# Front phase: when the scalar queue loads the wrap rows of the quad ring, and the waits around the ring's unit loads

A Trainium2 kernel in raw Bass, reviewed for correctness before it was run.

## The reference

~~~python
import numpy as np
import jax
import jax.numpy as jnp
def _softmax(x, axis=-1):
    return jax.nn.softmax(x, axis=axis)
def _gelu(x):
    return jax.nn.gelu(x, approximate=True)
def _silu(x):
    return jax.nn.silu(x)
def _sigmoid(x):
    return jax.nn.sigmoid(x)
def _layernorm(x, axis=-1, eps=1e-05):
    m = jnp.mean(x, axis=axis, keepdims=True)
    v = jnp.var(x, axis=axis, keepdims=True)
    return (x - m) / jnp.sqrt(v + eps)
def _scatter_add(tgt, idx, src, axis=0):
    return tgt.at[idx].add(src)
def _segment_sum(src, seg, n):
    return jax.ops.segment_sum(src, seg, n)
kernel_name = 'mk_gnn_resnorm_d2_gnn_r8_f4b518'
def setup_inputs(seed: int=0):
    np.random.seed(seed)
    _w = jnp.asarray
    def _rec_inputs():
        import jax
        import jax.numpy as jnp
        _gk = jax.random.key(seed)
        x = -1.686e-05 + 1 * jax.random.normal(jax.random.fold_in(_gk, 1), (6250, 160), jnp.float32)
        src = jax.random.randint(jax.random.fold_in(_gk, 2), (100000,), 0, 6250, jnp.int32)
        dst = jax.random.randint(jax.random.fold_in(_gk, 3), (100000,), 0, 6250, jnp.int32)
        _o = jnp.argsort(dst, stable=True)
        src = src[_o]
        dst = dst[_o]
        edge_attr_10 = jax.random.uniform(jax.random.fold_in(_gk, 12), (100000, 10), jnp.float32, 0.0, 1)
        edge_attr_32 = 0.000196303 + 1.00016 * jax.random.normal(jax.random.fold_in(_gk, 13), (100000, 32), jnp.float32)
        edge_attr_4 = -0.000107899 + 1.00008 * jax.random.normal(jax.random.fold_in(_gk, 14), (100000, 4), jnp.float32)
        node_vec1 = -0.00915711 + 0.999674 * jax.random.normal(jax.random.fold_in(_gk, 16), (6250, 1), jnp.float32)
        return (x, src, dst, edge_attr_10, edge_attr_32, edge_attr_4, node_vec1)
    x, src, dst, edge_attr_10, edge_attr_32, edge_attr_4, node_vec1 = _rec_inputs()
    def _L0_gnn_setup():
        import jax, jax.numpy as jnp
        import numpy as np
        MUL0_N, MUL1_N = (64, 32)
        MUL0_E, MUL1_E = (8, 8)
        MUL0_H, MUL1_H = (64, 32)
        N_NODES, N_EDGES = (6250, 100000)
        D_NODE = MUL0_N + 3 * MUL1_N
        D_EDGE = MUL0_E + 3 * MUL1_E
        D_HID = MUL0_H + 3 * MUL1_H
        def _split(x, mul0, mul1):
            s = x[..., :mul0]
            v = x[..., mul0:].reshape(x.shape[0], mul1, 3)
            return (s, v)
        def fctp_messages(x, e, W1, W2, W3, W4):
            xs, xv = _split(x, MUL0_N, MUL1_N)
            es, ev = _split(e, MUL0_E, MUL1_E)
            inv_sqrt2 = 1.0 / np.sqrt(2.0)
            s1 = jnp.einsum('ea,eb,abc->ec', xs, es, W1) * (1.0 / np.sqrt(MUL0_N * MUL0_E))
            s2 = jnp.einsum('eai,ebi,abc->ec', xv, ev, W2) * (1.0 / (np.sqrt(3.0) * np.sqrt(MUL1_N * MUL1_E)))
            out_s = (s1 + s2) * inv_sqrt2
            v1 = jnp.einsum('ea,ebi,abc->eci', xs, ev, W3) * (1.0 / np.sqrt(MUL0_N * MUL1_E))
            v2 = jnp.einsum('eai,eb,abc->eci', xv, es, W4) * (1.0 / np.sqrt(MUL1_N * MUL0_E))
            out_v = (v1 + v2) * inv_sqrt2
            return jnp.concatenate([out_s, out_v.reshape(out_v.shape[0], -1)], axis=-1)
        key = jax.random.key(seed)
        ks = jax.random.split(key, 12)
        node_features = jax.random.normal(ks[0], (N_NODES, D_NODE), dtype=jnp.float32)
        edge_index = jax.random.randint(ks[1], (2, N_EDGES), 0, N_NODES, dtype=jnp.int64)
        edge_attr_tensor = jax.random.normal(ks[2], (N_EDGES, D_EDGE), dtype=jnp.float32)
        node_attr_scalar_raw = jax.random.normal(ks[3], (N_NODES, 1), dtype=jnp.float32)
        W1 = jax.random.normal(ks[4], (MUL0_N, MUL0_E, MUL0_H), dtype=jnp.float32)
        W2 = jax.random.normal(ks[5], (MUL1_N, MUL1_E, MUL0_H), dtype=jnp.float32)
        W3 = jax.random.normal(ks[6], (MUL0_N, MUL1_E, MUL1_H), dtype=jnp.float32)
        W4 = jax.random.normal(ks[7], (MUL1_N, MUL0_E, MUL1_H), dtype=jnp.float32)
        Wm = jax.random.normal(ks[8], (D_HID, D_HID), dtype=jnp.float32) / np.sqrt(D_HID)
        bm = jnp.zeros((D_HID,), dtype=jnp.float32)
        Wu = jax.random.normal(ks[9], (D_NODE + D_HID, D_NODE), dtype=jnp.float32) / np.sqrt(D_NODE + D_HID)
        bu = jnp.zeros((D_NODE,), dtype=jnp.float32)
        return {'node_features': node_features, 'edge_index': edge_index, 'edge_attr_tensor': edge_attr_tensor, 'node_attr_scalar_raw': node_attr_scalar_raw, 'W1': W1, 'W2': W2, 'W3': W3, 'W4': W4, 'Wm': Wm, 'bm': bm, 'Wu': Wu, 'bu': bu}
    _L0_gnn_all = _L0_gnn_setup()
    _L0_gnn_in = {k: v for k, v in _L0_gnn_all.items() if k in ('W1', 'W2', 'W3', 'W4', 'Wm', 'bm', 'Wu', 'bu')}
    del _L0_gnn_all
    def _L1_gnn_setup():
        import jax, jax.numpy as jnp
        import numpy as np
        N_NODES = 6250
        N_EDGES = 100000
        MUL0, MUL1 = (64, 32)
        N_BASIS, N_RADIAL = (10, 100)
        W_NUMEL = 192
        NUM_NEIGHBORS = 16.0
        INV_SQRT3 = np.float32(1.0 / np.sqrt(3.0))
        RELU_GAIN = np.float32(np.sqrt(2.0))
        FAN_L2 = np.float32(np.sqrt(MUL0 + MUL1))
        def _fctp_scalar_attr(x0, x1, a, W0, W1):
            o0 = x0 @ W0 * a * (1.0 / np.sqrt(W0.shape[0]))
            o1 = jnp.einsum('nud,uw->nwd', x1, W1) * a[..., None] * (1.0 / np.sqrt(W1.shape[0]))
            return (o0, o1)
        key = jax.random.key(seed)
        ks = jax.random.split(key, 16)
        return {'node_input': jax.random.normal(ks[0], (N_NODES, MUL0 + 3 * MUL1), jnp.float32), 'node_attr': jnp.ones((N_NODES, 1), jnp.float32), 'edge_attr': jax.random.normal(ks[1], (N_EDGES, 4), jnp.float32), 'edge_length_embedded': jax.random.uniform(ks[2], (N_EDGES, N_BASIS), dtype=jnp.float32), 'W_si0': jax.random.normal(ks[3], (MUL0, MUL0), jnp.float32), 'W_si1': jax.random.normal(ks[4], (MUL1, MUL1), jnp.float32), 'W_l1_0': jax.random.normal(ks[5], (MUL0, MUL0), jnp.float32), 'W_l1_1': jax.random.normal(ks[6], (MUL1, MUL1), jnp.float32), 'W_l2_00': jax.random.normal(ks[7], (MUL0, MUL0), jnp.float32), 'W_l2_10': jax.random.normal(ks[8], (MUL1, MUL0), jnp.float32), 'W_l2_01': jax.random.normal(ks[9], (MUL0, MUL1), jnp.float32), 'W_l2_11': jax.random.normal(ks[10], (MUL1, MUL1), jnp.float32), 'W_fc1': jax.random.normal(ks[11], (N_BASIS, N_RADIAL), jnp.float32), 'W_fc2': jax.random.normal(ks[12], (N_RADIAL, W_NUMEL), jnp.float32), 'edge_src': jax.random.randint(ks[13], (N_EDGES,), 0, N_NODES), 'edge_dst': jax.random.randint(ks[14], (N_EDGES,), 0, N_NODES)}
    _L1_gnn_all = _L1_gnn_setup()
    _L1_gnn_in = {k: v for k, v in _L1_gnn_all.items() if k in ('W_si0', 'W_si1', 'W_l1_0', 'W_l1_1', 'W_l2_00', 'W_l2_10', 'W_l2_01', 'W_l2_11', 'W_fc1', 'W_fc2')}
    del _L1_gnn_all
    return {'x': x, 'src': src, 'dst': dst, 'edge_attr_10': edge_attr_10, 'edge_attr_32': edge_attr_32, 'edge_attr_4': edge_attr_4, 'node_vec1': node_vec1, 'L0_gnn_W1': _L0_gnn_in['W1'], 'L0_gnn_W2': _L0_gnn_in['W2'], 'L0_gnn_W3': _L0_gnn_in['W3'], 'L0_gnn_W4': _L0_gnn_in['W4'], 'L0_gnn_Wm': _L0_gnn_in['Wm'], 'L0_gnn_bm': _L0_gnn_in['bm'], 'L0_gnn_Wu': _L0_gnn_in['Wu'], 'L0_gnn_bu': _L0_gnn_in['bu'], 'L1_gnn_W_si0': _L1_gnn_in['W_si0'], 'L1_gnn_W_si1': _L1_gnn_in['W_si1'], 'L1_gnn_W_l1_0': _L1_gnn_in['W_l1_0'], 'L1_gnn_W_l1_1': _L1_gnn_in['W_l1_1'], 'L1_gnn_W_l2_00': _L1_gnn_in['W_l2_00'], 'L1_gnn_W_l2_10': _L1_gnn_in['W_l2_10'], 'L1_gnn_W_l2_01': _L1_gnn_in['W_l2_01'], 'L1_gnn_W_l2_11': _L1_gnn_in['W_l2_11'], 'L1_gnn_W_fc1': _L1_gnn_in['W_fc1'], 'L1_gnn_W_fc2': _L1_gnn_in['W_fc2']}
def reference(x, src, dst, edge_attr_10, edge_attr_32, edge_attr_4, node_vec1, L0_gnn_W1, L0_gnn_W2, L0_gnn_W3, L0_gnn_W4, L0_gnn_Wm, L0_gnn_bm, L0_gnn_Wu, L0_gnn_bu, L1_gnn_W_si0, L1_gnn_W_si1, L1_gnn_W_l1_0, L1_gnn_W_l1_1, L1_gnn_W_l2_00, L1_gnn_W_l2_10, L1_gnn_W_l2_01, L1_gnn_W_l2_11, L1_gnn_W_fc1, L1_gnn_W_fc2):
    import jax
    import jax.numpy as jnp
    def _L0_gnn_ref(node_features, edge_index, edge_attr_tensor, node_attr_scalar_raw, W1, W2, W3, W4, Wm, bm, Wu, bu):
        import jax, jax.numpy as jnp
        import numpy as np
        MUL0_N, MUL1_N = (64, 32)
        MUL0_E, MUL1_E = (8, 8)
        MUL0_H, MUL1_H = (64, 32)
        N_NODES, N_EDGES = (6250, 100000)
        D_NODE = MUL0_N + 3 * MUL1_N
        D_EDGE = MUL0_E + 3 * MUL1_E
        D_HID = MUL0_H + 3 * MUL1_H
        def _split(x, mul0, mul1):
            s = x[..., :mul0]
            v = x[..., mul0:].reshape(x.shape[0], mul1, 3)
            return (s, v)
        def fctp_messages(x, e, W1, W2, W3, W4):
            xs, xv = _split(x, MUL0_N, MUL1_N)
            es, ev = _split(e, MUL0_E, MUL1_E)
            inv_sqrt2 = 1.0 / np.sqrt(2.0)
            s1 = jnp.einsum('ea,eb,abc->ec', xs, es, W1) * (1.0 / np.sqrt(MUL0_N * MUL0_E))
            s2 = jnp.einsum('eai,ebi,abc->ec', xv, ev, W2) * (1.0 / (np.sqrt(3.0) * np.sqrt(MUL1_N * MUL1_E)))
            out_s = (s1 + s2) * inv_sqrt2
            v1 = jnp.einsum('ea,ebi,abc->eci', xs, ev, W3) * (1.0 / np.sqrt(MUL0_N * MUL1_E))
            v2 = jnp.einsum('eai,eb,abc->eci', xv, es, W4) * (1.0 / np.sqrt(MUL1_N * MUL0_E))
            out_v = (v1 + v2) * inv_sqrt2
            return jnp.concatenate([out_s, out_v.reshape(out_v.shape[0], -1)], axis=-1)
        row, col = (edge_index[0], edge_index[1])
        tp = fctp_messages(node_features[col], edge_attr_tensor, W1, W2, W3, W4)
        messages = tp @ Wm + bm
        agg = jax.ops.segment_sum(messages, row, num_segments=N_NODES)
        upd = jnp.concatenate([node_features, agg], axis=-1) @ Wu + bu
        return node_features + upd
    def _L1_gnn_ref(node_input, node_attr, edge_src, edge_dst, edge_attr, edge_length_embedded, W_si0, W_si1, W_l1_0, W_l1_1, W_l2_00, W_l2_10, W_l2_01, W_l2_11, W_fc1, W_fc2):
        import jax, jax.numpy as jnp
        import numpy as np
        N_NODES = 6250
        N_EDGES = 100000
        MUL0, MUL1 = (64, 32)
        N_BASIS, N_RADIAL = (10, 100)
        W_NUMEL = 192
        NUM_NEIGHBORS = 16.0
        INV_SQRT3 = np.float32(1.0 / np.sqrt(3.0))
        RELU_GAIN = np.float32(np.sqrt(2.0))
        FAN_L2 = np.float32(np.sqrt(MUL0 + MUL1))
        def _fctp_scalar_attr(x0, x1, a, W0, W1):
            o0 = x0 @ W0 * a * (1.0 / np.sqrt(W0.shape[0]))
            o1 = jnp.einsum('nud,uw->nwd', x1, W1) * a[..., None] * (1.0 / np.sqrt(W1.shape[0]))
            return (o0, o1)
        N = node_input.shape[0]
        x0 = node_input[:, :MUL0]
        x1 = node_input[:, MUL0:].reshape(N, MUL1, 3)
        a = node_attr
        h = jax.nn.relu(edge_length_embedded @ W_fc1 * (1.0 / np.sqrt(N_BASIS))) * RELU_GAIN
        w = h @ W_fc2 * (1.0 / np.sqrt(N_RADIAL))
        w0, w1, w2, w3 = (w[:, :64], w[:, 64:128], w[:, 128:160], w[:, 160:192])
        si0, si1 = _fctp_scalar_attr(x0, x1, a, W_si0, W_si1)
        l0, l1 = _fctp_scalar_attr(x0, x1, a, W_l1_0, W_l1_1)
        y0 = l0[edge_src]
        y1 = l1[edge_src]
        e0 = edge_attr[:, :1]
        e1 = edge_attr[:, 1:4]
        m0 = w0 * y0 * e0
        m1 = (w1 * y0)[:, :, None] * e1[:, None, :]
        m2 = (w2 * e0)[:, :, None] * y1
        m3 = w3 * jnp.einsum('eud,ed->eu', y1, e1) * INV_SQRT3
        inv = np.float32(1.0 / np.sqrt(NUM_NEIGHBORS))
        s0 = jax.ops.segment_sum(m0, edge_dst, num_segments=N) * inv
        s1 = jax.ops.segment_sum(m1, edge_dst, num_segments=N) * inv
        s2 = jax.ops.segment_sum(m2, edge_dst, num_segments=N) * inv
        s3 = jax.ops.segment_sum(m3, edge_dst, num_segments=N) * inv
        o0 = (s0 @ W_l2_00 + s3 @ W_l2_10) * a / FAN_L2
        o1 = (jnp.einsum('nud,uw->nwd', s1, W_l2_01) + jnp.einsum('nud,uw->nwd', s2, W_l2_11)) * a[..., None] / FAN_L2
        out0 = si0 + 0.5 * o0
        out1 = si1 + 0.5 * o1
        return jnp.concatenate([out0, out1.reshape(N, 3 * MUL1)], axis=1)
    edge_index = jnp.stack([src, dst])
    x = _layernorm(x + _L0_gnn_ref(x, edge_index, edge_attr_32, node_vec1, L0_gnn_W1, L0_gnn_W2, L0_gnn_W3, L0_gnn_W4, L0_gnn_Wm, L0_gnn_bm, L0_gnn_Wu, L0_gnn_bu), axis=-1)
    x = _layernorm(x + _L1_gnn_ref(x, node_vec1, src, dst, edge_attr_4, edge_attr_10, L1_gnn_W_si0, L1_gnn_W_si1, L1_gnn_W_l1_0, L1_gnn_W_l1_1, L1_gnn_W_l2_00, L1_gnn_W_l2_10, L1_gnn_W_l2_01, L1_gnn_W_l2_11, L1_gnn_W_fc1, L1_gnn_W_fc2), axis=-1)
    return x
_drawn_inputs = setup_inputs
def setup_inputs(seed=0):
    import zlib
    import numpy as np
    out = dict(_drawn_inputs(seed))
    spreads = {'L0_gnn_bm': (0.0, 0.1), 'L0_gnn_bu': (0.0, 0.28)}
    factors = {}
    for name, (base, spread) in spreads.items():
        noise = np.random.default_rng([zlib.crc32(name.encode()), seed]).standard_normal(out[name].shape)
        drawn = base * np.exp(spread * noise) if base else spread * noise
        out[name] = jnp.asarray(drawn.astype(out[name].dtype))
    for name, factor in factors.items():
        out[name] = (out[name] * factor).astype(out[name].dtype)
    return out
~~~

## The kernel before

This version passed the check below.

Parts that the change does not touch are left out, as marked.

~~~python
import math
from contextlib import ExitStack
import concourse.bass as bass
from concourse import mybir
F32 = mybir.dt.float32
I32 = mybir.dt.int32
BF16 = mybir.dt.bfloat16
ALU = mybir.AluOpType
ACT = mybir.ActivationFunctionType
AX = mybir.AxisListType
P = 128
NODES, EDGES = 6250, 100000
BLOCKS = 50
NODE_ROWS = BLOCKS * P
TILES = 784
PAD_NODE = NODES
CHUNK = 16
CHUNKS = TILES // CHUNK
BATCH = 4
BATCHES = TILES // BATCH
ENTRY = 6
FIELD = 8
PAIRS = TILES // 2
WINDOW = 4
SPAN = 40
FAST_BLOCKS = -(-NODES // P)
TPB = 4
BLOCK_EDGES = TPB * P
EDGE_BLOCKS = TILES // TPB
MEAN_NODES = 32
DRIFT = 50
SUB = 42
GROUP = 3 * SUB
GROUPS = -(-NODES // GROUP)
PART = 12
PARTS = NODES // GROUP // PART
TAIL = CHUNK * P
LAP = 3
LAP_NODES = LAP * GROUP
LAP_COLUMNS = 546
LAP_TAIL = LAP_COLUMNS - LAP_NODES
SUM_PARTS = 6
EDGE_PAIRS = -(-EDGES // (2 * P))
MSG = 320
TABLE_ROWS = NODE_ROWS + P
DUMP = NODE_ROWS
S, V, D = 64, 32, 160
ROWS = 18
SLOTS = ROWS * P
LEAST = 14 * P
NB = 32
GW = NB * D
MW = D + 1
RW = D + 2
UW = 384
COPIES = 4
EPS = 1e-5
# ... lines 58 to 72 left out
def unrolled(eng, tiles, unroll, *stages, at_body=None):
# ... lines 74 to 78 left out
    for step in range(tiles):
        if at_body and step % unroll == 0:
            at_body(step // unroll)
        for lead, fn in stages:
# ... lines 83 to 111 left out
def lap_ends(block):
    return block + 1 < EDGE_BLOCKS and lap_of(block + 1) > lap_of(block)
def build_program(nc, t, out):
    ctx = ExitStack()
    with ctx:
        def sb(name, shape, dt=F32, where=ctx):
            return where.enter_context(nc.sbuf_tensor(name, shape, dt))
        def ps(name, shape, where=ctx):
            return where.enter_context(nc.psum_tensor(name, shape, F32))
        def sem(name, where=ctx):
            return where.enter_context(nc.semaphore(name))
        def dram(name, shape):
            return nc.dram_tensor(name, shape, F32).ap()
# ... lines 125 to 132 left out
        v.length_parts = nc.dram_tensor("length_parts", (30, TILES * P + TAIL), BF16).ap()
        v.ring_places = nc.dram_tensor("ring_places", (1, BATCHES * ENTRY), I32).ap()
        v.near_rows = nc.dram_tensor("near_rows", (1, TILES * P), BF16).ap()
# ... lines 136 to 179 left out
def front_phase(nc, t, v):
    with ExitStack() as local:
        sb = lambda name, shape, dt=F32: v.sb(name, shape, dt, local)
        sem = lambda name: v.sem(name, local)
        TAIL_ROWS = SLOTS - LEAST
        LEAD = 3
        RANK_LEAD = 2
        CLEARED_AT_ONCE = 2
        CLEAR_PIECES = -(-FAST_BLOCKS // CLEARED_AT_ONCE)
        TAILS_CLEAR = CLEAR_PIECES + 4
        TILE_RING = 16
        SLOT_SETS = 4
        SET = 8
        SPREADS = 3
        IDS_LEAD = 6
        UNIT = NB // 2
        UNITS = 2 * FAST_BLOCKS
        RING = 5
        RING_QUADS = RING * UNIT
        WRAP = WINDOW - 1
# ... lines 200 to 258 left out
        features_spread = sem("features_spread")
        v.quads_in = quads_in = [sem(f"quads_in{n}") for n in range(RING)]
        v.ids_spread = ids_spread = sem("ids_spread")
        v.built = built = sem("built")
# ... lines 263 to 328 left out
        STARTS_AT = 6
        assert len(late_loads) <= CHUNKS - 8
        with nc.Block() as block:
            @block.sync
            def _(sp):
# ... lines 334 to 363 left out
                for c in range(CHUNKS):
                    for h in range(4):
                        batch = 4 * (c + 1) + h
                        if batch < BATCHES:
                            load_batch(batch)
                        if h == 2 and c + 4 < FAST_BLOCKS:
                            load_x(c + 4)
                        if h == 0 and 1 <= c <= CLEAR_PIECES:
                            clear((c - 1) * CLEARED_AT_ONCE, min(c * CLEARED_AT_ONCE, FAST_BLOCKS))
                    if c < len(late_loads):
# ... lines 374 to 398 left out
                pool.dma_start(v.places[:], v.ring_places).then_inc(tables_out, 16)
                for n, cleared_now in enumerate((zeros[:], fc1_all[:], v.w_post[:], v.w_nodes[:], v.w_tail[32:64, :])):
                    if n:
                        pool.wait_ge(late_cleared, n)
                    pool.memset(cleared_now, 0.0).then_inc(late_cleared, 1)
                unrolled(pool, TILES, CHUNK, (0, scatter))
            @block.tensor
            def _(pe):
                words = {}
                OF_RING = "a place is a quad between 0 and UNITS * UNIT less the ring's laps before it, a column 0 or D"
                def load_words(batch):
                    if batch >= BATCHES:
                        return
                    words[batch] = nc.values_load_multi_w_load_instructions(
                        v.places[:, ENTRY * batch:ENTRY * batch + BATCH], [mybir.EngineType.PE], min_val=0, max_val=2 ** 17 - 1,
                        skip_runtime_bounds_check_because="a word is a place and, FIELD bits up, a place or a column")[1]
                def unit(b, j):
                    if b >= FAST_BLOCKS:
                        return
                    n = b * PARTS6 + j
                    xs, into = alone[b % 2], p_unit[n % 2]
                    if n == 0:
                        pe.wait_ge(weights_scaled, 4)
                    if j == 0:
                        pe.wait_ge(x_in[b % 2], b // 2 * 64 + 64)
                    if n >= 2:
                        pe.wait_ge(units_taken, n - 1)
                    if j < 4:
                        last = pe.matmul(into[:], xs[j][:], wa[:], start=True, stop=True)
                    else:
                        m = 2 * (j - 4)
                        pe.matmul(into[:, 0:256], xs[m][:], wb[:], start=True, stop=True)
                        last = pe.matmul(into[:, 256:512], xs[m + 1][:], wb[:], start=True, stop=True)
                    last.then_inc(units_full, 1)
                def rank(b):
                    if b >= FAST_BLOCKS:
                        return
                    pe.wait_ge(counted, b + 1)
                    if b:
                        pe.wait_ge(held_ready, b)
                        pe.wait_ge(rank_chain, b * 7)
                    pe.matmul(p_rank[:, 0:FAST_BLOCKS], v.before[:], count[:], start=True, stop=False)
                    pe.matmul(p_rank[:, 0:FAST_BLOCKS], v.ones[:], v.held[b % 2][:], start=False, stop=True).then_inc(ranks_full, 1)
                def spread_ids(i, k):
                    pair = i * (CHUNK // 2) + k
                    if pair % 2:
                        return
                    batch, h = pair // 2, pair // 2 % 4
                    pe.wait_ge(edges_in[h], batch // 4 * 32 + 32)
                    if batch >= 2:
                        pe.wait_ge(built, batch - 1)
                    pe.matmul(p_node[batch % 2][:], v.ones2[:], id_rows[h][:], start=True, stop=True).then_inc(ids_spread, 1)
                def expand(i, k):
                    pair = i * (CHUNK // 2) + k
                    batch, bank_now = pair // 2, p_pair[pair % len(p_pair)]
                    if pair == 0:
                        pe.wait_ge(tables_out, 48)
                        load_words(0)
                        for u in range(2):
                            pe.wait_ge(quads_in[u], 16)
                    if pair == 4:
                        pe.wait_ge(quads_in[2], 16)
                    if k % 4 == 0 and pair:
                        u = i * 2 + k // 4 + 2
                        if u == RING - 1:
                            pe.wait_ge(quads_in[0], 32)
                        if u < UNITS:
                            pe.wait_ge(quads_in[u % RING], (u // RING + 1) * (32 if u % RING == 0 else 16))
                    if pair % 2 == 1:
                        load_words(batch + 1)
                    pe.wait_ge(built, batch + 1)
                    if pair >= len(p_pair):
                        pe.wait_ge(copied, pair - len(p_pair) + 1)
                    for n in range(2):
                        q = pair % 2 * 2 + n
                        slot = nc.s_assert_within(words[batch][q] & (2 ** FIELD - 1), 0, RING_QUADS - 1, skip_runtime_bounds_check_because=OF_RING)
                        for j in range(WINDOW - 1):
                            pe.matmul(bank_now[:, n * D:n * D + D], spread[batch % SPREADS][:, j, q * P:q * P + P],
                                      ring[:, bass.ds(slot + j, 1), :].rearrange("p a b -> p (a b)"), start=(n == 0 and j == 0), stop=False)
                    m = pair % 2
                    slot = nc.s_assert_within(words[batch][2 * m] >> FIELD, 0, RING_QUADS + WRAP - 1, skip_runtime_bounds_check_because=OF_RING)
                    column = nc.s_assert_within(words[batch][2 * m + 1] >> FIELD, 0, D, skip_runtime_bounds_check_because=OF_RING)
                    pe.matmul(bank_now[:, bass.ds(column, D)], spread[batch % SPREADS][:, WINDOW - 1, m * P:m * P + P],
                              ring[:, bass.ds(slot, 1), :].rearrange("p a b -> p (a b)"), start=False, stop=True).then_inc(expanded, 1)
                def produce(i, k):
                    if k < PARTS6:
                        unit(i + LEAD, k)
                    elif k == PARTS6:
                        rank(i + RANK_LEAD)
                for b in range(LEAD):
                    for j in range(PARTS6):
                        unit(b, j)
                    if b:
                        rank(b - 1)
                unrolled(pe, PAIRS, CHUNK // 2, (IDS_LEAD, spread_ids), (2, expand), (2, produce))
                pe.wait_ge(held_ready, FAST_BLOCKS)
                pe.wait_ge(copied, PAIRS)
                pe.wait_ge(units_taken, FAST_BLOCKS * PARTS6)
                violations = bank[0]
                pe.matmul(violations[0:FAST_BLOCKS, 16:17], v.held[FAST_BLOCKS % 2][:], v.ones[:, 0:1], start=True, stop=True)
                pe.matmul(violations[0:FAST_BLOCKS, 17:18], held_early[:], v.ones[:, 0:1], start=True, stop=True).then_inc(held_summed, 1)
                pe.wait_ge(loaded, 16 * len(late_loads))
                for m, (m0, m1) in enumerate(((0, P), (P, MW))):
                    pe.matmul(bank[1 + m][0:m1 - m0, 0:D], v.wm_t[:, 0, m0:m1], v.wu_bot[:, 0, :], start=True, stop=False)
                    last = pe.matmul(bank[1 + m][0:m1 - m0, 0:D], v.wm_t[0:32, 1, m0:m1], v.wu_bot[0:32, 1, :], start=False, stop=True)
                last.then_inc(merged, 1)
                pe.wait_ge(excess_ready, 1)
                pe.wait_ge(misfit_ready, 1)
                pe.matmul(violations[0:1, 0:1], chunk[:, 0:1], v.ones[0:CHUNKS, 0:1], start=True, stop=False)
                pe.matmul(violations[0:1, 0:1], misfit[:, 3:4], v.ones[0:FAST_BLOCKS, 0:1], start=False, stop=True).then_inc(violations_summed, 1)
                for k in range(2):
                    pe.matmul(bank[5][0:1, 8:9], excess[:, k:k + 1], v.ones[:, 0:1], start=(k == 0), stop=False)
                pe.matmul(bank[5][0:1, 8:9], fall[:, 2:3], v.ones[0:CHUNKS, 0:1], start=False, stop=True).then_inc(violations_summed, 1)
            @block.scalar
            def _(act):
                def take_unit(b, j):
                    if b >= FAST_BLOCKS:
                        return
                    n = b * PARTS6 + j
                    into, full = g[b % 2], p_unit[n % 2]
                    if j == 0:
                        act.wait_ge(g_cleared, b % 2 + 1)
                    if j == 0 and b >= 2:
                        act.wait_ge(g_out[b % 2], b // 2 * 16)
                    act.wait_ge(units_full, n + 1)
                    eight = full[:].rearrange("p (h b c) -> p h b c", h=2, c=V)
                    if j < 4:
                        last = act.copy(into[:, 8 * j:8 * j + 8, 0:S], full[:].rearrange("p (b c) -> p b c", c=S))
                    elif j == 4:
                        for c in range(3):
                            act.copy(into[:, 8 + 8 * c:16 + 8 * c, S + 32 * c:S + 32 * c + 32], eight[:, 0, :, :])
                        last = act.copy(into[:, 0:8, S:S + 32], eight[:, 1, :, :])
                    else:
                        act.copy(into[:, 0:8, S + 32:S + 64], eight[:, 0, :, :])
                        last = act.copy(into[:, 0:8, S + 64:S + 96], eight[:, 1, :, :])
                    last.then_inc(units_taken, 1)
                    if j == PARTS6 - 1:
                        act.wait_ge(units_taken, n + 1)
                        act.dma_start(v.products[b * P:b * P + P, :], into[:].rearrange("p b d -> p (b d)")).then_inc(g_out[b % 2], 16)
                def load_wrap(u):
                    quads = v.products.rearrange("(g n) (b c) -> (n b) g c", n=4, b=NB)
                    act.dma_start(ring[:, RING_QUADS:, :], quads[:, u * UNIT:u * UNIT + WRAP, :]).then_inc(quads_in[0], 16)
                def load_unit(u):
                    if u >= UNITS:
                        return
                    b, at = u // 2, u % RING * UNIT
                    if u == RING:
                        act.wait_ge(quads_in[0], 32)
                    act.wait_ge(g_out[b % 2], b // 2 * 16 + 16)
                    quads = v.products.rearrange("(g n) (b c) -> (n b) g c", n=4, b=NB)
                    act.dma_start(ring[:, at:at + UNIT, :], quads[:, u * UNIT:u * UNIT + UNIT, :]).then_inc(quads_in[u % RING], 16)
                    if u % RING == 0 and u:
                        load_wrap(u)
                def spread_features(batch):
                    if batch >= BATCHES:
                        return
                    h = batch % 4
                    act.wait_ge(edges_in[h], batch // 4 * 32 + 32)
                    for n in range(1, 4):
                        last = act.copy(features[h][32 * n:32 * n + 32, :, :], features[h][0:32, :, :])
                    last.then_inc(features_spread, 1)
                def copy_pair(i, k):
                    pair = i * (CHUNK // 2) + k
                    tile, at = 2 * pair, 2 * pair % TILE_RING
                    if pair % 2 == 0:
                        for n in range(BATCH if tile >= TILE_RING else 0):
                            act.wait_ge(scattered[at + n], 16 * (tile // TILE_RING))
                        act.copy(message[:, at:at + BATCH, MW:RW], v.local[:, tile:tile + BATCH].unsqueeze(2))
                    act.wait_ge(expanded, pair + 1)
                    act.copy(message[:, at:at + 2, 0:D], p_pair[pair % len(p_pair)][:, 0:2 * D].rearrange("p (n d) -> p n d", n=2)).then_inc(copied, 1)
                    if pair % 2 == 1:
                        spread_features(pair // 2 + 4)
                    if pair == 1:
                        load_unit(3)
                    if k % 4 == 3:
                        load_unit(i * 2 + k // 4 + 4)
                    if pair == 3:
                        load_wrap(0)
                def take(i, k):
                    if k < PARTS6:
                        take_unit(i + LEAD, k)
                for j in range(PARTS6):
                    take_unit(0, j)
                for j in range(PARTS6):
                    take_unit(1, j)
                    if j == 2:
                        load_unit(0)
                spread_features(0)
                load_unit(1)
                for j in range(PARTS6):
                    take_unit(2, j)
                for batch in range(1, 3):
                    spread_features(batch)
                load_unit(2)
                spread_features(3)
                act.wait_ge(ones_set, 1)
                unrolled(act, PAIRS, CHUNK // 2, (0, copy_pair), (0, take))
            @block.vector
            def _(dve):
                tables = Chain(dve, chain_sem)
                def scale_weights():
                    dve.wait_ge(weights_in, 16 * 6)
                    for weight, k in ((wa[0:S, :], K1), (wa[S:P, :], K2), (wb[0:S, :], K3), (wb[S:P, :], K4)):
                        dve.tensor_scalar(weight, weight, k, None, ALU.mult).then_inc(weights_scaled, 1)
                def buckets():
                    dve.wait_ge(sources_in, 16)
                    dve.tensor_scalar(bucket_int, v.src_int[:], 7, None, ALU.logical_shift_right).then_inc(apart, 1)
                    dve.tensor_scalar(local_int, v.src_int[:], P - 1, None, ALU.bitwise_and).then_inc(apart, 1)
                    dve.wait_ge(apart, 2)
                    dve.tensor_copy(v.bucket[:, 0:TILES], bucket_int).then_inc(apart, 1)
                    dve.tensor_copy(v.local[:], local_int).then_inc(apart, 1)
                def positions():
                    dve.wait_ge(grid_in, 32)
                    tables.step(dve.tensor_reduce(least, grid, AX.X, ALU.min))
                    tables.step(dve.tensor_reduce(most, grid, AX.X, ALU.max))
                    scale_weights()
                    tables.settle()
                    tables.link(dve.tensor_copy(ints[:, 0, :], least))
                    tables.link(dve.tensor_scalar(ints[:, 1, :], ints[:, 0, :], -4, None, ALU.bitwise_and))
                    tables.link(dve.tensor_copy(base, ints[:, 1, :]))
                    tables.link(dve.tensor_scalar(highest[:], lowest[:], float(4 * UNIT - WINDOW), float(UNITS * UNIT - WINDOW), ALU.add, ALU.min))
                    tables.step(dve.memset(highest[0:1, 0:8], float(2 * UNIT - WINDOW)))
                    tables.link(dve.tensor_scalar(small[:, 5, :], base, 0.25, None, ALU.mult))
                    tables.link(dve.tensor_tensor(small[:, 6, :], small[:, 5, :], lowest[:], ALU.max))
                    tables.link(dve.tensor_tensor(quad, small[:, 6, :], highest[:], ALU.min))
                    tables.link(dve.tensor_tensor(laps[:], quad.unsqueeze(2).broadcast_to([CHUNKS, CHUNK, 20]), turns[:].broadcast_to([CHUNKS, CHUNK, 20]), ALU.is_ge))
                    tables.link(dve.tensor_reduce(over, laps[:], AX.X, ALU.add))
                    tables.link(dve.scalar_tensor_tensor(ints[:, 2, :], over, float(-RING_QUADS), quad, ALU.mult, ALU.add))
                    tables.link(dve.tensor_tensor(over, most, base, ALU.subtract))
                    tables.link(dve.tensor_scalar(long[:], over, float(4 * WINDOW - 5), None, ALU.is_gt))
                    second = long[:].rearrange("c (p q) -> c p q", q=2)[:, :, 1]
                    of_pair = ints[:, 2, :].rearrange("c (p q) -> c p q", q=2)
                    of_batch = lambda n: fourth[:, n, :].rearrange("c (h m) -> c h m", m=2)
                    in_entry = lambda n: entry[:, :, 0:BATCH].rearrange("c h (m t) -> c h m t", t=2)[:, :, :, n]
                    of_tile = lambda n: ints[:, 2, :].rearrange("c (h m t) -> c h m t", m=2, t=2)[:, :, :, n]
                    tables.link(dve.tensor_tensor(fourth[:, 0, :], of_pair[:, :, 1], of_pair[:, :, 0], ALU.subtract))
                    tables.link(dve.tensor_tensor(fourth[:, 0, :], fourth[:, 0, :], second, ALU.mult))
                    tables.link(dve.tensor_tensor(fourth[:, 0, :], fourth[:, 0, :], of_pair[:, :, 0], ALU.add))
                    tables.link(dve.tensor_scalar(fourth[:, 0, :], fourth[:, 0, :], float(WINDOW - 1), None, ALU.add))
                    tables.step(dve.scalar_tensor_tensor(in_entry(0), of_batch(0), float(2 ** FIELD), of_tile(0), ALU.mult, ALU.add))
                    tables.link(dve.tensor_copy(fourth[:, 1, :], second))
                    tables.step(dve.scalar_tensor_tensor(in_entry(1), of_batch(1), float(D * 2 ** FIELD), of_tile(1), ALU.mult, ALU.add))
                    tables.settle()
                    dve.tensor_scalar(entry[:, :, BATCH:ENTRY], of_batch(1), float(P), None, ALU.mult).then_inc(tables_ready, 1)
                def nears():
                    dve.tensor_tensor(near, grid, ints[:, 1, :].unsqueeze(2).broadcast_to([CHUNKS, CHUNK, P]), ALU.subtract).then_inc(near_ready, 1)
                    tables.link(dve.tensor_scalar(quarter[:], quarter[:], 5, None, ALU.logical_shift_right))
                    tables.link(dve.tensor_copy(quarter_f[:], quarter[:]))
                    for j in range(WINDOW):
                        tables.step(dve.tensor_scalar(v.quarter_node[:, j:j + 1], quarter_f[:], float(4 * j), None, ALU.add))
                def steps_down():
                    nodes = grid.rearrange("c j e -> c (j e)")
                    tables.step(dve.tensor_tensor(falls[:, 0:CHUNK * P - 1], nodes[:, 0:CHUNK * P - 1], nodes[:, 1:], ALU.is_gt))
                    tables.link(dve.tensor_tensor(fall[:, 0:1], nodes[:, CHUNK * P - 1:], next_first[:], ALU.is_gt))
                    tables.link(dve.tensor_reduce(fall[:, 1:2], falls[:, 0:CHUNK * P - 1], AX.X, ALU.max))
                    tables.link(dve.tensor_tensor(fall[:, 2:3], fall[:, 0:1], fall[:, 1:2], ALU.add))
                def misfits():
                    tables.step(dve.tensor_scalar(small[:, 7, :], base, 0.25, None, ALU.mult))
                    tables.link(dve.tensor_tensor(over, most, base, ALU.subtract))
                    tables.link(dve.tensor_tensor(small[:, 5, :], small[:, 7, :], quad, ALU.subtract))
                    tables.link(dve.tensor_tensor(small[:, 5, :], small[:, 5, :], small[:, 5, :], ALU.mult))
                    tables.link(dve.tensor_scalar(small[:, 6, :], over, float(4 * WINDOW - 1), 0.0, ALU.subtract, ALU.max))
                    tables.link(dve.tensor_tensor(small[:, 7, :], small[:, 5, :], small[:, 6, :], ALU.add))
                    of_pair = long[:].rearrange("c (p q) -> c p q", q=2)
                    tables.link(dve.tensor_tensor(fourth[:, 2, :], of_pair[:, :, 0], of_pair[:, :, 1], ALU.mult))
                    tables.link(dve.tensor_reduce(fourth[:, 3, 0:1], fourth[:, 2, :], AX.X, ALU.add))
                    tables.link(dve.tensor_reduce(chunk[:, 0:1], small[:, 7, :], AX.X, ALU.add))
                    tables.link(dve.tensor_tensor(chunk[:, 0:1], chunk[:, 0:1], fourth[:, 3, 0:1], ALU.add))
                def block_bases():
                    dve.wait_ge(firsts_in, 16)
                    tables.step(dve.tensor_copy(v.block_base[:, 1:], tile_first.rearrange("p (b j) -> p b j", j=TPB)[:, 1:, 0]))
                    tables.link(dve.memset(v.block_base[:, 0:1], 0.0))
                    tables.step(dve.tensor_tensor(v.sum_column[:], v.block_base[0:1, :], origin[:], ALU.subtract))
                    tables.step(dve.tensor_tensor(steps[:, 0:EDGE_BLOCKS - 1], v.block_base[:, 1:], v.block_base[:, 0:EDGE_BLOCKS - 1], ALU.subtract))
                    tables.step(dve.tensor_scalar(steps[:, EDGE_BLOCKS - 1:], v.block_base[:, EDGE_BLOCKS - 1:], -1.0, float(NODES - 1), ALU.mult, ALU.add))
                    tables.link(dve.tensor_tensor(course[:], course[:], v.block_base[:], ALU.subtract))
                    tables.step(dve.tensor_scalar(beyond[:, 0, :], steps[:], float(SUB - 1), None, ALU.is_gt, ALU.add, accum_out=excess[:, 0:1]))
                    tables.link(dve.tensor_tensor(course[:], course[:], course[:], ALU.mult))
                    dve.tensor_scalar(beyond[:, 1, :], course[:], float(DRIFT * DRIFT), None, ALU.is_gt, ALU.add, accum_out=excess[:, 1:2]).then_inc(excess_ready, 1)
                def weights():
                    dve.wait_ge(loaded, 16 * len(late_loads))
                    dve.tensor_copy(v.src_col[:], v.src_int[:])
                    dve.tensor_copy(v.dst_col[:], v.dst_int[:])
                    for weight, k in ((v.w_nodes[0:S, 0:128], 1.0 / math.sqrt(S)), (v.w_nodes[S:P, 128:320], 1.0 / math.sqrt(V)),
                                      (v.w_out0, 0.125 / math.sqrt(96.0)), (v.w_out1, 0.125 / math.sqrt(96.0)),
                                      (v.fc1, math.sqrt(2.0 / 10.0)), (v.fc2, 0.1),
                                      (fc1_all, math.sqrt(2.0 / 10.0)), (v.w_post, 0.125 / math.sqrt(96.0))):
                        whole = weight[:, :]
                        dve.tensor_scalar(whole, whole, k, None, ALU.mult).then_inc(scaled, 1)
                    dve.wait_ge(scaled, 8)
                    dve.tensor_scalar(v.fc2[:, 160:192], v.fc2[:, 160:192], 1.0 / math.sqrt(3.0), None, ALU.mult)
                def weight_parts():
                    dve.tensor_copy(fc1_part[0][:], fc1_all[:]).then_inc(fc1_split, 1)
                    for n in range(1, 3):
                        dve.wait_ge(fc1_split, 2 * n - 1)
                        dve.tensor_tensor(fc1_all[:], fc1_all[:], fc1_part[n - 1][:], ALU.subtract).then_inc(fc1_split, 1)
                        dve.wait_ge(fc1_split, 2 * n)
                        dve.tensor_copy(fc1_part[n][:], fc1_all[:]).then_inc(fc1_split, 1)
                    dve.wait_ge(fc1_split, 5)
                    for n in range(3):
                        dve.tensor_copy(v.fc1_parts[32 * n:32 * n + 32, :], fc1_part[n][32 * n:32 * n + 32, :])
                def tally(b):
                    if b >= FAST_BLOCKS:
                        return
                    own = v.bucket[:, b * CHUNK:b * CHUNK + CHUNK]
                    if b:
                        dve.wait_ge(rank_chain, b * 5)
                    chain = Chain(dve, tie_chain, b * 7)
                    chain.step(dve.tensor_tensor(hot[:], own.unsqueeze(1).broadcast_to([P, FAST_BLOCKS, CHUNK]),
                                                 v.count_row[:, 0:FAST_BLOCKS].unsqueeze(2).broadcast_to([P, FAST_BLOCKS, CHUNK]), ALU.is_equal))
                    chain.link(dve.tensor_tensor(ties[:], own.unsqueeze(2).broadcast_to([P, CHUNK, CHUNK]),
                                                 own.unsqueeze(1).broadcast_to([P, CHUNK, CHUNK]), ALU.is_equal))
                    dve.tensor_reduce(count[:], hot[:], AX.X, ALU.add).then_inc(counted, 1)
                    chain.link(dve.tensor_tensor(ties[:], ties[:], v.earlier[:], ALU.mult))
                    for w in (8, 4, 2):
                        chain.link(dve.tensor_tensor(ties[:, :, 0:w], ties[:, :, 0:w], ties[:, :, w:2 * w], ALU.add))
                    chain.step(dve.tensor_tensor(tied[:], ties[:, :, 0:1].rearrange("p a b -> p (a b)"), ties[:, :, 1:2].rearrange("p a b -> p (a b)"), ALU.add))
                    assert chain.n == 7
                def settle_places(b):
# ... lines 718 to 761 left out
                def between(i, h):
                    if h == 0:
                        settle_places(i + RANK_LEAD - 1)
                    if h == 1:
                        tally(i + RANK_LEAD)
                    if h == 3 and i in side:
                        side[i]()
                dve.memset(message[:, :, D:MW], 1.0).then_inc(ones_set, 1)
# ... lines 770 to 806 left out
def layer0(nc, t, v):
    with ExitStack() as local:
        U = COPIES
        N = 4
# ... lines 811 to 821 left out
        PIECES = 16
        SPLIT_LEAD = 3
        PIECE = 10 * (TILES * P + TAIL) // P // PIECES
# ... lines 825 to 848 left out
        rows_in, scattered, placed_before = v.scattered[U:2 * U], v.scattered[0:U], 16 * CHUNKS
        zeroed, cleared, quads_before = v.quads_in[3], v.quads_in[4], 16 * 19
        idx_ready, idx_before = v.ids_spread, BATCHES
        prepared, prepared_before = v.slots_taken, BATCHES // 2
# ... lines 853 to 857 left out
        STEPS = 5
# ... lines 859 to 882 left out
        with nc.Block() as block:
# ... lines 884 to 972 left out
            def nodes_vector(dve, fast):
# ... lines 974 to 977 left out
                def split_some(i, k):
                    b = i * N + k
                    if b % 3 and b // 3 < PIECES:
                        take_part(b // 3, b % 3)
                dve.sem_inc(raw_chain, 3 * N)
# ... lines 983 to 1063 left out
            def nodes_tensor(pe, fast):
# ... lines 1065 to 1071 left out
                def turn_sums(i, k):
                    b = i * N + k
                    pe.wait_ge(loads[k], i * 48 + 48)
                    if isinstance(i, int) and i == 0:
                        pe.wait_ge(bias_row, k + 1)
                    if fast:
# ... lines 1078 to 1126 left out
            def nodes_scalar(act, fast):
# ... lines 1128 to 1151 left out
                def cast_some(i, k):
                    b = i * N + k
                    m = b // 3
                    if b % 3 == 0:
                        if 0 < m <= PIECES:
                            cast_part(m - 1, 2)
                        if m < PIECES:
                            cast_part(m, 0)
                    elif b % 3 == 2 and m < PIECES:
                        cast_part(m, 1)
                if fast:
# ... lines 1163 to 1181 left out
def layer1_edges(nc, t, v, out):
    with ExitStack() as local:
        U = COPIES
# ... lines 1185 to 1192 left out
        R = 12
        Y_RING = 16
        HIDDEN_RING = 3
        LOADED = 2
        LOAD_RING = 4
        LOADS = EDGE_BLOCKS // LOADED
        COLUMNS = 4
# ... lines 1200 to 1256 left out
        CLEARS = 16 * COPIES * (TABLE_ROWS // P // 3)
        STEPS = 5
        BPP = TPB // 2
# ... lines 1260 to 1283 left out
        with nc.Block() as block:
# ... lines 1285 to 1335 left out
            def fast_gpsimd(pool):
                def gather(b, c):
                    pair, d = b * BPP + c, b // LOADED
                    if b % LOADED == 0 and c == 0:
                        pool.wait_ge(rec_in[d % LOAD_RING], 16 * (d // LOAD_RING) + 16)
                    if tiles_of(b) < TPB:
# ... lines 1342 to 1370 left out
            def fast_vector(dve):
# ... lines 1372 to 1382 left out
                def select(b, c):
# ... lines 1384 to 1388 left out
                    for n in range(2):
                        j, r = 2 * c + n, (2 * pair + n) % R
                        dve.scalar_tensor_tensor(f_hot[:, r, :, :], v.count_row[:, 0:SUB].unsqueeze(1).broadcast_to([P, 4, SUB]), b_column[b % COLUMNS][:, j:j + 1],
                                                 record(b)[:, j, 2:6].bitcast(F32).unsqueeze(2).broadcast_to([P, 4, SUB]), ALU.is_equal, ALU.mult)
                    if c == 0 and b + 1 < EDGE_BLOCKS:
                        localise(b + 1)
                def carry(b):
# ... lines 1396 to 1424 left out
                def finish(i):
                    if i and i % PART == 0:
                        scale_part(i // PART - 1)
                    chain = Chain(dve, end_dve, i * 6)
# ... lines 1429 to 1488 left out
            def fast_tensor(pe):
# ... lines 1490 to 1508 left out
                def add_up(b, c):
                    pair = b * BPP + c
                    if c == 0 and b >= 2:
                        pe.wait_ge(sums_taken, b - 1)
                    pe.wait_ge(weighed, pair + 1)
                    def turned(j):
                        r = (2 * pair + j) % R
                        return pe.matmul(p_acc[b % 2][0:3 * SUB, D:MSG], f_hot[:, r, 1:4, :].rearrange("p s n -> p (s n)"), f_msg[:, r, 1, :],
                                         start=(c == 0 and j == 0), stop=(pair == last_pair(b) and j == 1))
                    def level(j):
                        r = (2 * pair + j) % R
# ... lines 1520 to 1634 left out
def layer1_nodes(nc, t, v, out):
    with ExitStack() as local:
# ... lines 1637 to 1649 left out
        STEPS = 6
        LOADS = COPIES
        FULL = NODES // P
        WHOLE = NODES // GROUP
        LAST = slice(PARTS * PART, GROUPS)
# ... lines 1655 to 1747 left out
def kernel(**inputs):
# ... lines 1749 to 1758 left out
    EP = TILES * P
    EB = EP + TAIL
# ... lines 1761 to 1790 left out
    t = {k[3:]: nc.dram_tensor(k, w.shape, mybir.dt.from_np(w.dtype), kind="ExternalInput").ap() for k, w in arrays.items()}
    out = nc.dram_tensor("out_0", (NODES, D), F32, kind="ExternalOutput").ap()
# ... lines 1793 to 1795 left out
~~~

## The change

The ring of node products holds five units plus three wrap rows, which repeat the start of the unit in slot 0 so that a window can run past the ring's end. The change takes the wrap load out of `load_unit` and issues it three pairs later, just before the tensor engine needs it. `load_wrap` now waits until the same unit's load and everything before it on `quads_in[0]` have landed. That wait takes the place of the special case for `u == RING`, so unit 5 can be requested without stalling the scalar engine.

~~~diff
--- before.py
+++ after.py
@@ -535,21 +535,19 @@
                     if j == PARTS6 - 1:
                         act.wait_ge(units_taken, n + 1)
                         act.dma_start(v.products[b * P:b * P + P, :], into[:].rearrange("p b d -> p (b d)")).then_inc(g_out[b % 2], 16)
                 def load_wrap(u):
+                    if u:
+                        act.wait_ge(quads_in[0], u // RING * 32 + 16)
                     quads = v.products.rearrange("(g n) (b c) -> (n b) g c", n=4, b=NB)
                     act.dma_start(ring[:, RING_QUADS:, :], quads[:, u * UNIT:u * UNIT + WRAP, :]).then_inc(quads_in[0], 16)
                 def load_unit(u):
                     if u >= UNITS:
                         return
                     b, at = u // 2, u % RING * UNIT
-                    if u == RING:
-                        act.wait_ge(quads_in[0], 32)
                     act.wait_ge(g_out[b % 2], b // 2 * 16 + 16)
                     quads = v.products.rearrange("(g n) (b c) -> (n b) g c", n=4, b=NB)
                     act.dma_start(ring[:, at:at + UNIT, :], quads[:, u * UNIT:u * UNIT + UNIT, :]).then_inc(quads_in[u % RING], 16)
-                    if u % RING == 0 and u:
-                        load_wrap(u)
                 def spread_features(batch):
                     if batch >= BATCHES:
                         return
                     h = batch % 4
@@ -573,8 +571,12 @@
                     if k % 4 == 3:
                         load_unit(i * 2 + k // 4 + 4)
                     if pair == 3:
                         load_wrap(0)
+                    if k % 4 == 2:
+                        loaded_before = i * 2 + k // 4 + 3
+                        if loaded_before % RING == 0 and loaded_before < UNITS:
+                            load_wrap(loaded_before)
                 def take(i, k):
                     if k < PARTS6:
                         take_unit(i + LEAD, k)
                 for j in range(PARTS6):
~~~

## The check

The check is the build for the chip, then a run in the instruction-level simulator with its race detector on. The run must end, and the outputs must be finite and agree with the reference within bounds. The ways it can end:

A. it passes
B. a data race: two accesses to the same memory (SBUF, PSUM or DRAM) that nothing orders, a PSUM bank conflict among them
C. a semaphore race: a wait that different increments can meet, or an increment or clear that is not ordered with a wait and can change what the wait sees
D. deadlock or hang: instructions wait on each other for ever, whether the build finds the cycle, the simulator stops, or the run times out
E. NaN or inf turns up in an output or on the way
F. wrong values: finite, but they differ from the reference by more than the check allows
G. a read of memory that was never written or still holds another tile's data, or an access out of bounds
H. the build refuses the kernel: no space, an operand or instruction that the hardware rules do not allow, or a check of the builder such as low-precision accumulation
I. the chip stops the program with an error

## The review, before the run

**Schedule.** On ACT, pair 4m+3 issues `load_unit(m + 4)`: unit 4 at pair 3, unit 5 at pair 7, unit 10 at pair 27. `load_wrap(0)` stays at pair 3. The new branch at pair 4m+2 has `loaded_before = m + 3`, so wrap 5 goes out at pair 10, wrap 10 at pair 30 and wrap 95 at pair 370. PE at pair 4m handles `u = m + 2`: unit 4 at pair 8, unit 5 at pair 12, unit 10 at pair 32.

**Totals on `quads_in[0]`.** Unit 0 brings it to 16, wrap 0 to 32, unit 5 to 48, wrap 5 to 64, unit 10 to 80 and wrap 10 to 96. The new wait `u // RING * 32 + 16` is 48 for u=5 and 80 for u=10. Each is the sum of everything issued by then, so those waits are unambiguous. PE's 64 and 96 are full sums too. The last unit of slot 0 is 95, below UNITS = 98, and its wrap is issued once.

**Overwriting the wrap rows.** Wrap 5 and wrap 0 write the same `ring[:, RING_QUADS:, :]`. Wrap 5 now waits for 48, which includes wrap 0, so this is ordered. By the limits in `highest`, and assuming the hidden `lowest` steps one unit per four pairs, windows cross from unit 4 to unit 5 only in pairs 12 to 23. Wrap 5 at pair 10 and wrap 10 at pair 30 avoid those readers. Issuing the wraps later only increases the distance from the previous lap's readers.

**Deadlock.** Wrap 5 needs `expanded` ≥ 11 and unit 5's load, which was issued at pair 7. PE blocks on 64 only at pair 12, so there is no cycle. Later laps have the same spacing.

**Source rows.** `load_unit(u)` has already waited on `g_out` before wrap u is issued on the same engine, so the products are in DRAM.

**Least trusted: the removed `act.wait_ge(quads_in[0], 32)` before unit 5.** PE has an intermediate wait on this semaphore at pair 8: `if u == RING - 1: pe.wait_ge(quads_in[0], 32)`. It is meant to be met by unit 0 (16) plus wrap 0 (16).

ACT issues wrap 0 at pair 3 and unit 5 at pair 7. At pair 7 ACT has waited only for `expanded` ≥ 8, meaning PE pairs 0 to 7. None of those pairs waits for wrap 0, because PE's wait for 32 comes at pair 8. The other ACT waits in between do not help. `units_full` reaches no further than what PE produces alongside pair 5, `edges_in` concerns edge loads, and `g_out[0]` ≥ 32 concerns the product store.

So wrap 0 and unit 5 can be in flight together, both adding 16 to `quads_in[0]`. If unit 5 lands first, the count is 32 without wrap 0, and PE passes on the wrong increment. Partial increments from both can also add up to 32. The Trainium skill's DMA page says completion is not FIFO per issuing engine and warns against two in-flight DMAs sharing one semaphore. The later ACT wait for 48 at pair 10 comes too late for the PE wait at pair 8.

The old code closed this by holding unit 5 until 32 had been reached. Later laps do not need such a hold: ACT issues unit 10 after `expanded` ≥ 28, well after PE's wait for 64 at pair 12.

The values would probably still be right, since pairs 8 to 11 should stay within slot 79. The fault is in the meaning of the semaphore, not in the numbers. A detector that treated DMAs of one queue as ordered would let it pass, but the old special wait suggests that it does not.

**Other points.** Shapes, dtypes and numerics are unchanged. `quads_before = 16 * 19` concerns slots 3 and 4, which still receive 19 loads each.

Chances: A 17%, B 5%, C 73%, D 2%, E 0.5%, F 1%, G 0.5%, H 0.5%, I 0.5%.

Forecast: C.

## The result

The version failed with a semaphore race.

~~~text
SemaphoreRace: Activation (I-35322) increments semaphore 135:quads_in0 from 32 to 48 and is not ordered after PE (I-4612)'s wait for it >= 32, which can be met by Activation (I-35290) (incremented it to 32) and also by this update: on hardware the wait may pass after either.
~~~

## The repair

A later version passed the same check. Against the failing version:

~~~diff
--- before.py
+++ after.py
@@ -538,18 +538,20 @@
                 def load_wrap(u):
                     if u:
                         act.wait_ge(quads_in[0], u // RING * 32 + 16)
                     quads = v.products.rearrange("(g n) (b c) -> (n b) g c", n=4, b=NB)
                     act.dma_start(ring[:, RING_QUADS:, :], quads[:, u * UNIT:u * UNIT + WRAP, :]).then_inc(quads_in[0], 16)
                 def load_unit(u):
                     if u >= UNITS:
                         return
                     b, at = u // 2, u % RING * UNIT
+                    if u % RING == 0 and u:
+                        act.wait_ge(quads_in[0], u // RING * 32)
                     act.wait_ge(g_out[b % 2], b // 2 * 16 + 16)
                     quads = v.products.rearrange("(g n) (b c) -> (n b) g c", n=4, b=NB)
                     act.dma_start(ring[:, at:at + UNIT, :], quads[:, u * UNIT:u * UNIT + UNIT, :]).then_inc(quads_in[u % RING], 16)
                 def spread_features(batch):
                     if batch >= BATCHES:
                         return
                     h = batch % 4
                     act.wait_ge(edges_in[h], batch // 4 * 32 + 32)
                     for n in range(1, 4):
~~~

## Why

**Fault.** The change deleted these two lines from `load_unit`:

`if u == RING:`
`    act.wait_ge(quads_in[0], 32)`

PE still has an intermediate wait on the same semaphore: `if u == RING - 1: pe.wait_ge(quads_in[0], 32)`. It is meant to be met by unit 0 (16) plus wrap 0 (16).

**Order of events.** The additions to `quads_in[0]` come in this order on ACT:
- Unit 0, before the pair loop: 0 to 16.
- Wrap 0, by `if pair == 3: load_wrap(0)`: 16 to 32.
- Unit 5, by `load_unit(i * 2 + k // 4 + 4)` at pair 7 (i = 0, k = 7, so 0 + 1 + 4 = 5): 32 to 48.

By this count the message's I-35290, which "incremented it to 32", is the wrap 0 load. I-35322, "from 32 to 48", is the unit 5 load.

On PE, u = i * 2 + k // 4 + 2 equals 4 at pair 8 (i = 1, k = 0). That is the only PE wait for 32 on this semaphore in the code shown, so it is I-4612.

When ACT issues unit 5 at pair 7, it has waited for `expanded` to reach 8, which covers PE's pairs 0 to 7. PE's wait for 32 comes after those, at pair 8, so nothing places the increment after it. Nothing on ACT makes wrap 0 land first either. With both loads in flight after the count of 16, either one can bring it to 32. This is what the message says: the wait "can be met by" the wrap load "and also by this update".

The wait added in `load_wrap`, 48 for u = 5, does not replace the deleted one. It runs at pair 10, after unit 5 has already been issued.

**Repair.** `if u % RING == 0 and u:` with `act.wait_ge(quads_in[0], u // RING * 32)` in `load_unit` removes the fault. For u = 5 it waits for 32, exactly as the deleted lines did. Unit 5 is then issued only after unit 0 and wrap 0 have both landed, so none of its increments can help PE to 32. It cures the race rather than silencing the check: the value 32 again means two particular loads. It is the only difference between the failing and the passing version.

The later wrap schedule and the wait inside `load_wrap` stay in the passing version, so they are not the cause.

**What is not settled.** The repair also waits for 64 before unit 10, for 96 before unit 15, and so on. Nothing shown says these are needed. The version before the change had only the u = 5 wait and passed. Unit 10 is issued at pair 27, after `expanded` has reached 28, so PE is already past its wait for 64 at pair 12. The new wrap schedule with the original `u == RING` wait alone was not run. The message does not say that PE read any wrong byte.

## On a chip

On a chip the wait could pass too early: the Trainium skill's page "DMA: Bandwidth & Descriptors" says that DMA completion is not FIFO per issuing engine and that two DMAs in flight on one semaphore can fill its count between them. Wrong values are not shown: by the visible limit in `highest`, if the hidden `lowest` is 16 at pairs 8 to 11, windows there end no later than row 16 + 60 + 3 = 79, below the wrap rows, and PE's wait for 64 at pair 12 covers all four loads issued on `quads_in[0]` by then. On that reading the harm is a wait that no longer means what it should, more than data known to be lost.

## The review in hindsight

The review was right. The deciding step was to look past the totals, which all add up, to PE's intermediate wait `if u == RING - 1: pe.wait_ge(quads_in[0], 32)`, and to ask which increments could be outstanding when it runs. It placed wrap 0 at pair 3, unit 5 at pair 7 and the wait at pair 8. It then checked that ACT's waits up to pair 7, `expanded` at 8 among them, do not order unit 5 after the wait. The tool's values 32 and 48 match that account.

It also saw that the new wait for 48 comes "too late for the PE wait at pair 8", and that later laps need no such hold, which agrees with the version before passing with the u = 5 wait alone. It kept the semaphore's meaning apart from the numbers and did not forecast wrong values.

## What to carry to other kernels

When a change removes or moves a wait on a semaphore that several DMAs share, list every wait on that semaphore on all engines, intermediate values included. For each one, find which increments can be in flight when it runs. A wait placed before a later load does not protect a threshold that an earlier load can already meet. Totals that add up are not enough: two DMAs on one queue may land in either order, so where a wait's value is meant to count the first without the second, the second must be held until the first has landed or until the waiter has passed.
